# A change to a kernel

A Trainium2 kernel in raw Bass. Each change is traced through the code before it is run; then its result is given, and at the end why.

## The inputs

From the reference program:

~~~python
kernel_name = 'mk_xattn_ffn_d2_seqx_r4_218cd8'
~~~

The reference program's inputs, by name, type and shape:

~~~text
x: float32 [4, 1024, 256]
ctx_1024: float32 [4, 77, 256]
mask_SxS2_bk1: bool [1024, 77]
L0_xattn_W_q: float32 [256, 256]
L0_xattn_b_q: float32 [256]
L0_xattn_W_k: float32 [256, 256]
L0_xattn_b_k: float32 [256]
L0_xattn_W_v: float32 [256, 256]
L0_xattn_b_v: float32 [256]
L0_xattn_W_o: float32 [256, 256]
L0_xattn_b_o: float32 [256]
L0_ffn_Wg: float32 [256, 32]
L0_ffn_W1: float32 [32, 256, 128]
L0_ffn_W2: float32 [32, 128, 256]
L0_ffn_W3: float32 [32, 256, 128]
L0_ffn_Ws1: float32 [256, 256]
L0_ffn_Ws2: float32 [256, 256]
L0_ffn_Ws3: float32 [256, 256]
L1_xattn_Wq: float32 [256, 256]
L1_xattn_bq: float32 [256]
L1_xattn_Wk: float32 [256, 256]
L1_xattn_bk: float32 [256]
L1_xattn_Wv: float32 [256, 256]
L1_xattn_bv: float32 [256]
L1_xattn_We: float32 [256, 256]
L1_xattn_be: float32 [256]
L1_ffn_k0: bool [512, 1024]
L1_ffn_k1: bool [1024, 1024]
L1_ffn_k2: bool [1024, 256]
L1_ffn_s0: float32 []
L1_ffn_s1: float32 []
L1_ffn_s2: float32 []
~~~

## The kernel

This version passes the check below. Parts that the changes do not touch are left out, as marked.

~~~python
import math
from contextlib import ExitStack
import concourse.bass as bass
from concourse import mybir
F32, F32R = mybir.dt.float32, mybir.dt.float32r
BF16, F16 = mybir.dt.bfloat16, mybir.dt.float16
I32, U32, U8 = mybir.dt.int32, mybir.dt.uint32, mybir.dt.uint8
ALU = mybir.AluOpType
ACT = mybir.ActivationFunctionType
X_AXIS = mybir.AxisListType.X
ds = bass.ds
P = 128
BATCH, SEQ, D = 4, 1024, 256
KC = D // P
TOKENS = BATCH * SEQ
# ... lines 16 to 19 left out
BT = SEQ // P
HEADS, HD = 16, 16
KEYS, KPAD, KEYW = 77, 80, 78
GROUPS = 4
GROUP = P // GROUPS
HG = HEADS // GROUPS
HH = HEADS // 2
# ... lines 27 to 29 left out
SCALE = 1.0 / 4.0
# ... lines 31 to 41 left out
HALF = AHEAD // 2
# ... lines 43 to 55 left out
def below(t, k):
    return isinstance(t, int) and t < k
# ... lines 58 to 79 left out
def build(nc, a, out):
# ... lines 81 to 102 left out
    X = always("X", [P, TILES, D])
    ident = always("ident", [P, P])
    ident_b = always("ident_b", [P, P], BF16)
    ones = always("ones", [P, P])
    ones_b = always("ones_b", [P, P], BF16)
    before = always("before", [P, P], BF16)
    head_of_row = always("head_of_row", [P, HH])
    side_of_row = always("side_of_row", [P, 2])
    minus_ident = always("minus_ident", [P, P], F32R)
# ... lines 112 to 116 left out
    ctxT = always("ctxT", [P, KC, BATCH * KEYS])
    zero_row = always("zero_row", [P, 512])
    QT = always("QT", [P, KC, TOKENS])
    KB = always("KB", [P, BATCH, KC, 2, KEYW])
# ... lines 121 to 125 left out
    scale = always("scale", [P, 1])
    mask8 = B0[:].rearrange("p c n -> p (c n)").bitcast(BF16)[:, 0:SEQ // P * KEYS].rearrange("p (n k) -> p n k", k=KEYS)
    qt_flat = QT[:].rearrange("p c n -> p (c n)")
# ... lines 129 to 163 left out
    def by_group(W, c):
        return W[:, c, :].rearrange("p (r o w) -> p o r w", r=GROUPS, o=KC)
    def in_groups(W, c):
        return W[:, c, :].rearrange("p (o r w) -> p o r w", r=GROUPS, o=KC)
    def columns(sp, dst, row, loaded):
        turned = row.rearrange("(r o w) -> r w o", r=GROUPS, o=KC)
        with nc.allow_non_contiguous_dma(reason="one value of a bias to each partition"):
            for r in range(GROUPS):
                sp.dma_start(dst[r * GROUP:(r + 1) * GROUP, :], turned[r]).then_inc(loaded, 16)
# ... lines 173 to 183 left out
    class KeysValues:
        def __init__(self, st, carve, w, psK, psE):
            self.w, self.psK, self.psE = w, psK, psE
            self.wk, self.wv, self.WK = (carve(n, [P, KC, D]) for n in ("wk", "wv", "WK"))
            self.KT = carve("KT", [P, KC, BATCH, KEYS])
            self.VS = carve("VS", [KEYS, BATCH, HEADS, VW])
# ... lines 190 to 192 left out
            self.bv = carve("bv", [KEYS, D])
            self.v_top = space(st, "v_top", [KEYS, 1])
            self.v_ends = space(st, "v_ends", [KEYS, 2])
# ... lines 196 to 206 left out
        def load(self, sp):
# ... lines 208 to 210 left out
            sp.dma_start(self.bv, self.w["bv"].rearrange("(i n) -> i n", i=1).to_broadcast([KEYS, D])).then_inc(self.bv_in, 16)
        def store(self, sp):
            for b in range(BATCH):
                sp.wait_ge(self.v_out, b // 2 + 1)
                sp.dma_start(v_rows[b, :, 0:KEYS, :].rearrange("h k v -> k h v"),
# ... lines 216 to 225 left out
        def keys(self, pe):
            pe.wait_ge(self.k_ready, KC)
            for o in range(KC):
                for c in range(KC):
                    last = pe.matmul(self.psK[o][:, 0:BATCH * KEYS], self.WK[:, c, o * P:(o + 1) * P], ctxT[:, c, :],
                                     start=c == 0, stop=c == KC - 1)
                last.then_inc(self.k_done, 1)
        def keys_out(self, act):
            act.wait_ge(self.rows_in, 16 * GROUPS)
            for o in range(KC):
                act.wait_ge(self.k_done, o + 1)
                act.activation(self.KT[:, o], self.psK[o][:, 0:BATCH * KEYS].rearrange("p (b k) -> p b k", k=KEYS),
                               ACT.Identity, bias=self.bk[:, o:o + 1]).then_inc(self.k_out, 1)
        def values(self, pe):
            pe.wait_ge(self.v_in, 16)
            for b in range(BATCH):
                if b % 2 == 0:
                    pe.wait_ge(self.k_out, b // 2 + 1)
                dst = self.psK[b // 2][0:KEYS, b % 2 * D:(b % 2 + 1) * D]
                for c in range(KC):
                    last = pe.matmul(dst, ctxT[:, c, b * KEYS:(b + 1) * KEYS], self.wv[:, c, :], start=c == 0, stop=c == KC - 1)
                if b % 2:
                    last.then_inc(self.v_done, 1)
        def values_out(self, dve):
            dve.wait_ge(self.vs_blank, 1)
            dve.wait_ge(self.bv_in, 16)
            for h in range(2):
                dve.wait_ge(self.v_done, h + 1)
                dve.tensor_tensor(self.VS[:, 2 * h:2 * h + 2, :, 0:HD],
                                  self.psK[h][0:KEYS, :].rearrange("p (b h v) -> p b h v", b=2, v=HD),
                                  self.bv.rearrange("p (h v) -> p h v", v=HD).unsqueeze(1).to_broadcast(
                                      [KEYS, 2, HEADS, HD]), ALU.add).then_inc(self.v_out, 1)
        def blanks(self, eng):
            eng.memset(self.VS[:, :, :, HD:VW], 1.0).then_inc(self.vs_blank, 1)
            eng.memset(KB[:, :, :, :, KEYS:KEYW], 0.0)
        def place_keys(self, eng):
            for o in range(KC):
                eng.wait_ge(self.k_out, o + 1)
                for b in range(BATCH):
                    eng.tensor_tensor(
                        KB[:, b, o, :, 0:KEYS], self.KT[:, o, b].unsqueeze(1).to_broadcast([P, 2, KEYS]),
                        side_of_row[:].unsqueeze(2).to_broadcast([P, 2, KEYS]), ALU.mult)
        def place_values(self, eng):
            eng.wait_ge(self.v_back, 16 * BATCH)
            for c in range(PCH):
                last = eng.tensor_tensor(
                    self.VC[:, :, 3 * c:3 * c + 3], self.VR[:, :, c].unsqueeze(2).to_broadcast([P, BATCH, 3, VW]),
                    head_of_pair[:, c, HEAD0[c]:HEAD0[c] + 3].unsqueeze(1).unsqueeze(3).to_broadcast(
# ... lines 274 to 282 left out
        def turn_top(self, pe):
            pe.wait_ge(self.v_topped, 1)
            pe.transpose(self.psE[0:1, 0:KEYS], self.v_top[:], ident[0:KEYS, 0:KEYS]).then_inc(self.v_turned, 1)
        def power(self, dve):
            own = self.own
            dve.wait_ge(self.v_turned, 1)
            own.done(dve.tensor_reduce(self.v_max[:], self.psE[0:1, 0:KEYS], X_AXIS, ALU.max))
# ... lines 290 to 298 left out
        def scale(self, dve):
# ... lines 300 to 302 left out
        def high(self, act):
# ... lines 304 to 308 left out
            act.activation(v1[:, :, 0:HD], v[:, :, 0:HD], ACT.Identity, scale=v_scale[:, 0:1]).then_inc(self.v1_out, 1)
# ... lines 310 to 317 left out
    class Queries:
        def __init__(self, st, w):
# ... lines 320 to 324 left out
            self.shift = [space(st, "shift", [P, MT]) for _ in range(2)]
# ... lines 326 to 334 left out
        def power(self, pool, m):
# ... lines 336 to 338 left out
            pool.tensor_scalar(self.shift[m % 2][:], self.norm.mv[m % 2][:, :, 0], -1.0, None, ALU.mult)
            self.norm.power(pool, m, m % 2)
            pool.wait_ge(self.norm.rstd_ready, m + 1)
            pool.tensor_tensor(self.shift[m % 2][:], self.shift[m % 2][:], self.norm.rstd[m % 2][:],
# ... lines 343 to 351 left out
        def apply(self, act, m):
# ... lines 353 to 355 left out
            for t in range(MT):
                last = act.activation(self.XN[m % 2][:, t:t + 1, :], X[:, m * MT + t:m * MT + t + 1, :], ACT.Identity,
                                      bias=self.shift[m % 2][:, t:t + 1], scale=self.norm.rstd[m % 2][:, t:t + 1])
# ... lines 359 to 364 left out
        def out(self, act, m):
            if m == 0:
                act.wait_ge(self.bias_in, 16 * GROUPS)
            for o in range(KC):
                act.wait_ge(self.q_done, m * KC + o + 1)
                act.activation(QT[:, o, m * MW:(m + 1) * MW], self.psQ[:, o], ACT.Identity,
# ... lines 371 to 387 left out
    def front(w):
        st = ExitStack()
        q = Queries(st, w)
        ctx = space(st, "ctx", [KEYS, BATCH, D])
        mask_u = space(st, "mask_u", [P, SEQ // P, KEYS], U8)
        iota_i = space(st, "iota_i", [P, EXPERTS + 2], I32)
        pair_i = space(st, "pair_i", [P, TILES, TOPK], I32)
        zero_v = space(st, "zero_v", [BATCH * HEADS, (KPAD - KEYS) * VW])
# ... lines 396 to 401 left out
        with nc.Block() as block:
            @block.sync
            def _(sp):
# ... lines 405 to 415 left out
                sp.dma_start(v_rows[:, :, KEYS:KPAD, :].rearrange("b h k v -> (b h) (k v)"),
# ... lines 417 to 422 left out
            def _(pool):
# ... lines 424 to 428 left out
                ready.done(pool.affine_select(out=head_of_row[:], in_=ones[:, 0:HH], compare_op=ALU.is_ge,
                                              fill=0.0, base=0, pattern=[[-HD, HH]], channel_multiplier=1))
                ready.done(pool.affine_select(out=head_of_row[:], in_=head_of_row[:], compare_op=ALU.is_ge,
                                              fill=0.0, base=HD - 1, pattern=[[HD, HH]], channel_multiplier=-1))
# ... lines 433 to 436 left out
                pool.affine_select(out=ident_b[:], in_=ones[:], compare_op=ALU.is_equal, fill=0.0, base=0,
# ... lines 438 to 459 left out
            def _(dve):
# ... lines 461 to 468 left out
                for m in range(MACROS):
                    if m + 2 < MACROS:
                        stats(m + 2)
                    if m == 0:
# ... lines 473 to 476 left out
                        dve.tensor_scalar(minus_ident[:], ident[:], -1.0, None, ALU.mult)
# ... lines 478 to 482 left out
                    if m == 3:
                        kv.scale(dve)
                    if m == 4:
                        dve.wait_ge(mask_in, 16)
                        dve.tensor_scalar(mask8, mask_u[:], MASKED, None, ALU.mult)
# ... lines 488 to 490 left out
            def _(act):
                for c in range(KC):
                    act.wait_ge(ctx_turned, c + 1)
                    act.activation(ctxT[:, c, :].rearrange("p (b k) -> p b k", k=KEYS),
                                   q.psQ[:, c].rearrange("p (b k) -> p b k", b=BATCH)[:, :, 0:KEYS],
# ... lines 496 to 511 left out
            def _(pe):
                pe.wait_ge(ident_ready, 1)
                pe.wait_ge(ctx_in, 16)
                for c in range(KC):
                    for b in range(BATCH):
                        last = pe.transpose(q.psQ[:, c, b * P:b * P + KEYS], ctx[:, b, c * P:(c + 1) * P],
                                            ident[0:KEYS, 0:KEYS])
# ... lines 519 to 533 left out
        st = ExitStack()
        q = Queries(st, w)
        G = [space(st, "G", [P, MT, TOPK * D]) for _ in range(GBUFS)]
        fetched = [sem("fetched") for _ in range(GBUFS)]
        halves = [sem("halves") for _ in range(2)]
        summed, sum_own = sem("summed"), sem("sum_own")
        with nc.Block() as block:
            @block.sync
            def _(sp):
                def rows_of(m, lo, hi):
                    return y_rows[(m * MT + lo) * P * TOPK:(m * MT + hi) * P * TOPK, :].rearrange(
                        "(t p k) d -> p t (k d)", p=P, k=TOPK)
                def fetch(m):
                    if m >= GBUFS:
                        sp.wait_ge(summed, m - GBUFS + 1)
                    sp.dma_start(G[m % GBUFS][:], rows_of(m, 0, MT)).then_inc(fetched[m % GBUFS], 16)
                for h in range(2):
                    sp.dma_start(G[0][:, 2 * h:2 * h + 2, :], rows_of(0, 2 * h, 2 * h + 2)).then_inc(halves[h], 16)
                q.load(sp)
                for m in range(1, MACROS):
                    fetch(m)
            @block.gpsimd
            def _(pool):
                for m in range(MACROS):
                    q.power(pool, m)
            @block.vector
            def _(dve):
                own = Steps(dve, sum_own)
                def add_up(m, lo, hi):
                    x = X[:, m * MT + lo:m * MT + hi, :]
                    for k in range(TOPK):
                        own.done(dve.tensor_tensor(x, x, G[m % GBUFS][:, lo:hi, k * D:(k + 1) * D], ALU.add))
                for m in range(MACROS):
                    if m == 0:
                        for h in range(2):
                            dve.wait_ge(halves[h], 16)
                            add_up(0, 2 * h, 2 * h + 2)
                    else:
                        dve.wait_ge(fetched[m % GBUFS], 16 * (m // GBUFS if m % GBUFS == 0 else m // GBUFS + 1))
                        add_up(m, 0, MT)
                    dve.sem_inc(summed, 1)
                    q.stats(dve, m)
            @block.scalar
            def _(act):
                q.weights_high(act)
                q.apply(act, 0)
                q.high(act, 0)
                q.apply(act, 1)
                for m in range(MACROS):
                    if m + 1 < MACROS:
                        q.high(act, m + 1)
                    if m + 2 < MACROS:
                        q.apply(act, m + 2)
                    q.out(act, m)
            @block.tensor
            def _(pe):
                q.turn_in(pe, 0)
                for m in range(MACROS):
                    if m + 1 < MACROS:
                        q.turn_in(pe, m + 1)
                    q.products(pe, m)
        st.close()
    def attend(w, masked, clear_outputs, load_ahead, tail):
        st = ExitStack()
        PR = [space(st, "PR", [P, HEADS, KPAD]) for _ in range(2)]
        PHT = [space(st, "PHT", [P, PCH, P], F16) for _ in range(2)]
        PLT = [space(st, "PLT", [P, PCH, P], F16) for _ in range(2)]
        mx = [space(st, "mx", [P, HEADS], F32R) for _ in range(2)]
        rden = space(st, "rden", [P, HEADS])
        CX = [space(st, "CX", [P, HEADS, HD]) for _ in range(2)]
        CT = space(st, "CT", [P, KC, P])
        wo = space(st, "wo", [P, KC, D])
        bo = space(st, "bo", [P, D])
        psS = banks(st, "psS", [P, GROUPS, 512])
        psT = [banks(st, "psT", [P, 512]) for _ in range(2)]
        psO = banks(st, "psO", [P, 512])
        psM = banks(st, "psM", [P, 512])
        loaded, padded, scored, max_ready, shifted, expd, turned, hi_out, lo_out = (sem(s) for s in (
            "loaded", "padded", "scored", "max_ready", "shifted", "expd", "turned", "hi_out", "lo_out"))
        pv_done, rden_ready, normed, c_turned, c_out, y_done, added, biased, y_cleared, wo_scaled = (sem(s) for s in (
# ... lines 614 to 620 stand in the diff
            for t in range(TILES + 3):
# ... lines 622 to 628 stand in the diff
        tail.join(added, psS)
        with nc.Block() as block:
            @block.sync
            def _(sp):
                tail.sync(sp)
                sp.dma_start(wo[:], w["wo"].rearrange("(c p) n -> p c n", p=P)).then_inc(loaded, 16)
                sp.dma_start(bo[:], w["bo"].rearrange("(o n) -> o n", o=1).to_broadcast([P, D])).then_inc(loaded, 16)
                if load_ahead:
                    load_ahead(sp)
                if clear_outputs:
                    y_flat = y_rows.rearrange("(p n) d -> p (n d)", p=P)
                    width, n = zero_row[:].shape[1], 16
                    for i in range(0, TOKENS * TOPK * D // P, n * width):
                        sp.dma_start(y_flat[:, i:i + n * width].rearrange("p (n w) -> p n w", w=width),
                                     zero_row[:].unsqueeze(1).to_broadcast([P, n, width])).then_inc(y_cleared, 16)
                    sp.wait_ge(y_cleared, 16 * (TOKENS * TOPK * D // P // (n * width)))
            @block.gpsimd
            def _(pool):
                for u in range(2):
                    pool.memset(PR[u][:, :, KEYS:KPAD], 0.0).then_inc(padded, 1)
                pool.wait_ge(loaded, 32)
                for t in range(TILES):
                    pool.tensor_tensor(X[:, t:t + 1, :], X[:, t:t + 1, :], bo[:].unsqueeze(1),
                                       ALU.add).then_inc(biased, 1)
                for t in range(-4, 3):
                    tail.gpsimd(pool, t)
            @block.vector
            def _(dve):
                def maximum(t, u, h):
# ... lines 658 to 664 stand in the diff
                    dve.wait_ge(hi_out, NG * t + g + 1)
                    if g == 0 and not below(t, 2):
                        dve.wait_ge(pv_done, t - 1)
                    dve.tensor_tensor(PLT[u][:, lo:hi], piece(u, g), PHT[u][:, lo:hi], ALU.subtract).then_inc(lo_out, 1)
                def norm(t, u):
                    dve.wait_ge(pv_done, t + 1)
                    o = psO[:, 0:HEADS * VW].rearrange("p (h v) -> p h v", v=VW)
                    dve.reciprocal(rden[:], o[:, :, HD]).then_inc(rden_ready, 1)
                    dve.wait_ge(rden_ready, t + 1)
                    if not below(t, 2):
                        dve.wait_ge(c_turned, t - 1)
                    dve.tensor_tensor(CX[u][:], o[:, :, 0:HD], rden[:].unsqueeze(2).to_broadcast([P, HEADS, HD]),
                                      ALU.mult).then_inc(normed, 1)
                def residual(t):
                    dve.wait_ge(y_done, t + 1)
                    dve.wait_ge(biased, t + 1)
                    dve.tensor_tensor(X[:, t:t + 1, :], X[:, t:t + 1, :], psM[:, D:2 * D].unsqueeze(1),
                                      ALU.add).then_inc(added, 1)
                def body(t, u):
                    if ok(t - 2):
                        norm(t - 2, u)
                    if ok(t + 1):
                        maximum(t + 1, 1 - u, 0)
                        maximum(t + 1, 1 - u, 1)
                    if ok(t):
                        low(t, u, 0)
                    if ok(t - 3):
                        residual(t - 3)
                    if ok(t):
                        low(t, u, 1)
                        low(t, u, 2)
                for h in range(2):
                    maximum(0, 0, h)
                dve.wait_ge(loaded, 32)
                dve.tensor_scalar(wo[:], wo[:], v_scale[:, 1:2], None, ALU.mult).then_inc(wo_scaled, 1)
                steady(body, lambda t: tail.vector(dve, t - TILES))
            @block.scalar
            def _(act):
                def exps(t, u, h):
# ... lines 704 to 711 stand in the diff
                    if g == 0 and not below(t, 2):
                        act.wait_ge(pv_done, t - 1)
                    act.activation(PHT[u][:, lo:hi], piece(u, g), ACT.Copy).then_inc(hi_out, 1)
                def context_out(t):
                    act.wait_ge(c_turned, t + 1)
                    if not below(t, 1):
                        act.wait_ge(y_done, t)
                    act.activation(CT[:], psM[:, 0:D].rearrange("p (c q) -> p c q", q=P), ACT.Copy).then_inc(c_out, 1)
                def body(t, u):
                    if ok(t):
                        high(t, u, 0)
                        high(t, u, 1)
                    if ok(t + 1):
                        exps(t + 1, 1 - u, 0)
                        exps(t + 1, 1 - u, 1)
                    if ok(t):
                        high(t, u, 2)
                    if ok(t - 2):
                        context_out(t - 2)
                act.wait_ge(padded, 2)
                for h in range(2):
                    exps(0, 0, h)
# ... lines 734 to 765 stand in the diff
                    lo, hi = CHUNKS[g]
                    for c in range(lo, hi):
                        last = pe.transpose(piece(u, g)[:, c - lo], flat[:, c * P:(c + 1) * P], ident[:])
                    last.then_inc(turned, 1)
                def values(t, u):
                    b = t // BT
                    if not below(t, 1):
                        pe.wait_ge(normed, t)
                    pe.wait_ge(lo_out, NG * t + NG)
                    for c in range(PCH):
                        for part, vs in ((PHT[u], (V1, V2)), (PLT[u], (V1,))):
                            for v in vs:
                                last = pe.matmul(
                                    psO[:, HEAD0[c] * VW:(HEAD0[c] + 3) * VW], part[:, c], v[:, b, c, :],
                                    start=c == 0 and part is PHT[u] and v is V1,
                                    stop=c == PCH - 1 and part is PLT[u], skip_group_check=True)
                    last.then_inc(pv_done, 1)
                def turn_context(t, u):
                    pe.wait_ge(normed, t + 1)
                    if not below(t, 1):
                        pe.wait_ge(added, t)
                    for c in range(KC):
                        last = pe.transpose(psM[:, c * P:(c + 1) * P],
                                            CX[u][:].rearrange("p h v -> p (h v)")[:, c * P:(c + 1) * P], ident[:])
                    last.then_inc(c_turned, 1)
                def project(t):
                    if below(t, 1):
                        pe.wait_ge(wo_scaled, 1)
                    pe.wait_ge(c_out, t + 1)
                    for c in range(KC):
                        last = pe.matmul(psM[:, D:2 * D], CT[:, c], wo[:, c, :], start=c == 0, stop=c == KC - 1)
# ... lines 797 to 803 stand in the diff
                    if ok(t - 3):
                        project(t - 3)
                    if from_end(t, TILES, 1):
                        tail.tensor(pe, t - TILES)
                    if ok(t + 1):
                        shift(t + 1, 1 - u, 0)
                        shift(t + 1, 1 - u, 1)
                    if ok(t):
                        turn_probs(t, u, 2)
                    if ok(t - 2):
# ... lines 814 to 820 stand in the diff
                    body(t, t % 2)
        st.close()
    class Chosen:
        def __init__(self, make):
            self.mx, self.sm, self.rs = (make(n, [P, MT]) for n in ("mx", "sm", "rs"))
            self.top = make("top", [P, MT, 8])
            self.idx = make("idx", [P, MT, 8], U32)
            self.idf = make("idf", [P, MT, TOPK])
            self.hot = make("hot", [P, MT, TOPK, EXPERTS], BF16)
            self.chosen = make("chosen", [P, MT, EXPERTS], BF16)
        def shift(self, dve, own, psL, dl, shifted):
            own.done(dve.tensor_reduce(self.mx, psL, X_AXIS, ALU.max))
            dve.tensor_tensor(dl, psL, self.mx.unsqueeze(2).to_broadcast([P, MT, EXPERTS]),
                              ALU.subtract).then_inc(shifted, 1)
        def pick(self, dve, own, el, sc):
            own.done(dve.tensor_reduce(self.sm, el, X_AXIS, ALU.add))
            own.done(dve.reciprocal(self.rs, self.sm))
            own.done(dve.tensor_tensor(sc, el, self.rs.unsqueeze(2).to_broadcast([P, MT, EXPERTS]), ALU.mult))
            for t in range(MT):
                last = dve.max(self.top[:, t, :], sc[:, t, :])
            own.done(last)
            for t in range(MT):
                last = dve.max_index(self.idx[:, t, :], self.top[:, t, :], sc[:, t, :])
            own.done(last)
            own.done(dve.tensor_copy(self.idf, self.idx[:, :, 0:TOPK]))
            own.done(dve.tensor_tensor(
                self.hot, self.idf.unsqueeze(3).to_broadcast([P, MT, TOPK, EXPERTS]),
                expert_id[:].unsqueeze(1).unsqueeze(1).to_broadcast([P, MT, TOPK, EXPERTS]), ALU.is_equal))
        def mark(self, dve, picked):
            with nc.allow_low_precision("zeros and ones"):
                dve.tensor_reduce(self.chosen, self.hot.rearrange("p t k e -> p t e k"), X_AXIS,
                                  ALU.add).then_inc(picked, 1)
    def all_logits(pe, psL, XT, wg, done):
        for t in range(MT):
            for c in range(KC):
                last = pe.matmul(psL[:, t, :], XT[:, c, t * P:(t + 1) * P], wg[:, c, :], start=c == 0, stop=c == KC - 1)
        last.then_inc(done, 1)
    class Tail:
        def __init__(self, norm, XN, name):
            self.norm, self.XN = norm, XN
            self.xn_ready, self.turned = sem(f"{name}_xn_ready"), sem(f"{name}_turned")
        def join(self, added, psS):
            self.added, self.psX = added, psS[:, 0:KC, :]
            self.psL = psS[:, KC, 0:MT * EXPERTS].rearrange("p (t e) -> p t e", e=EXPERTS)
        def sync(self, sp):
            pass
        def gpsimd(self, pool, t):
            if t in (-3, -2):
                self.norm.power(pool, t + 3, t + 3)
        def statistics(self, dve, t):
            if t in (-4, -3):
                dve.wait_ge(self.added, (t + 5) * MT)
                self.norm.stats(dve, t + 4, t + 4)
            if t == -2:
                self.norm.apply(dve, 0, 0, self.XN, self.xn_ready)
        def turn_first(self, pe):
            pe.wait_ge(self.xn_ready, 1)
            turn(pe, self.XN, self.psX).then_inc(self.turned, 1)
    class RouteTail(Tail):
        def __init__(self, norm):
            in_b1, in_b2, spare = carver(b1_flat), carver(b2_flat), carver(qt_flat[:, SPARE_QUERIES:])
            def make(name, shape, dt=F32):
                if dt is BF16:
                    return spare(name, shape[:-1] + [shape[-1] // 2]).bitcast(BF16)
                return spare(name, shape, dt)
            super().__init__(norm, in_b1("XC", [P, MT, D]), "gate")
            in_b1("HS", [P, KC, MW])
            in_b1("prod", [P, MT, TOPK, EXPERTS])
            self.pos, self.pen, self.dl, self.el, self.sc = (
                in_b1(n, [P, MT, EXPERTS]) for n in ("pos", "pen", "dl", "el", "sc"))
            in_b2("w2", [P, KC, D])
            self.wg = in_b2("wg", [P, KC, EXPERTS])
            self.XT = spare("XT", [P, KC, MW])
            self.first = Chosen(make)
            self.gate_in, self.xt_out, self.l_done, self.l_shift, self.l_exp, self.chosen_s, self.own_s = (
                sem(n) for n in ("gate_in", "gate_xt_out", "gate_l_done", "gate_l_shift", "gate_l_exp", "gate_chosen",
                                 "gate_own"))
            self.own = None
        def sync(self, sp):
            sp.dma_start(self.wg, a["wg"].rearrange("(c p) n -> p c n", p=P)).then_inc(self.gate_in, 16)
        def vector(self, dve, t):
            self.statistics(dve, t)
            if t == 0:
                self.own = Steps(dve, self.own_s)
                dve.wait_ge(self.l_done, 1)
                self.first.shift(dve, self.own, self.psL, self.dl, self.l_shift)
            if t == 1:
                dve.wait_ge(self.l_exp, 1)
                self.first.pick(dve, self.own, self.el, self.sc)
                self.first.mark(dve, self.chosen_s)
        def scalar(self, act, t):
# ... lines 912 to 914 left out
            if t == 0:
                act.wait_ge(self.l_shift, 1)
                act.activation(self.el, self.dl, ACT.Exp).then_inc(self.l_exp, 1)
# ... lines 918 to 941 left out
    def route(norm, tail, counts, plan_all, own_f, next_w, load_down):
# ... lines 943 to 973 left out
        picks = [tail.first] + [later[m % 2] for m in range(1, MACROS)]
# ... lines 975 to 987 left out
        with nc.Block() as block:
# ... lines 989 to 1029 left out
            def _(dve):
# ... lines 1031 to 1036 left out
                def gate(m, u):
                    dve.wait_ge(l_done, m + 1)
                    picks[m].shift(dve, own, psL, dl, l_shift)
# ... lines 1040 to 1044 left out
                def place(m, u):
# ... lines 1046 to 1048 left out
                    own.done(dve.tensor_tensor(pos, psC[:, 0:MT, :], counts[:].unsqueeze(1).to_broadcast(
# ... lines 1050 to 1054 left out
                    own.done(dve.scalar_tensor_tensor(
                        out=pos, in0=expert_id[:].unsqueeze(1).to_broadcast([P, MT, EXPERTS]), scalar=float(REGION),
                        in1=pos, op0=ALU.mult, op1=ALU.add))
                    own.done(dve.tensor_tensor(prod, picks[m].hot, pos.unsqueeze(2).to_broadcast(
# ... lines 1059 to 1066 left out
                def plan():
# ... lines 1068 to 1080 left out
                    own.done(dve.tensor_tensor(le[:], ends[k][:].unsqueeze(1).to_broadcast([P, 2, EXPERTS]),
                                               tile_id[:].unsqueeze(2).to_broadcast([P, 2, EXPERTS]), ALU.is_le))
                    own.done(dve.tensor_tensor(lew[:], le[:], ntile[:].unsqueeze(1).to_broadcast([P, 2, EXPERTS]), ALU.mult))
# ... lines 1084 to 1111 left out
                def body(m, u):
# ... lines 1113 to 1123 left out
                    if m == TOP_AT + 1:
                        kv.scale(dve)
# ... lines 1126 to 1150 left out
            def _(act):
# ... lines 1152 to 1157 left out
                def exps(m):
                    act.wait_ge(l_shift, m + 1)
                    act.activation(el, dl, ACT.Exp).then_inc(l_exp, 1)
# ... lines 1161 to 1271 left out
    def experts(W13, W2, w_loaded, plan_all, own_f, binary):
        st = ExitStack()
        XG = space(st, "XG", [P, AHEAD, ROW])
        mine = [space(st, "mine", [P, HALF, TOPK]) for _ in range(2)]
        both = [space(st, "both", [P, HALF, 2, TOPK]) for _ in range(2)]
# ... lines 1277 to 1295 left out
        with nc.Block() as block:
# ... lines 1297 to 1325 left out
            def _(act):
                def turned_out(j, v):
                    act.wait_ge(turned, j + 1)
                    if not below(j, 2):
# ... lines 1330 to 1333 left out
                def body(j, u, g):
                    act.wait_ge(h_done, j + 1)
                    if not below(j, 2):
# ... lines 1337 to 1345 left out
            def _(dve):
                own = Steps(dve, meta_own, META_STEPS)
                def meta(j, h, g):
                    rows = XG[:, h * HALF:(h + 1) * HALF, :]
# ... lines 1350 to 1352 left out
                    own.done(dve.tensor_tensor(mine[h][:], rows[:, :, D:D + TOPK],
                                               own_f[:, ds(j, HALF)].unsqueeze(2).to_broadcast([P, HALF, TOPK]),
                                               ALU.is_equal))
                    own.done(dve.tensor_tensor(both[h][:], rows[:, :, D + TOPK:].rearrange("p t (b k) -> p t b k", b=2),
                                               mine[h][:].unsqueeze(2).to_broadcast([P, HALF, 2, TOPK]), ALU.mult))
                    own.done(dve.tensor_reduce(to_gate[h][:], both[h][:], X_AXIS, ALU.add))
                    if not below(j, AHEAD):
# ... lines 1360 to 1369 left out
                def body(j, u, g):
                    if u % HALF == 2:
                        meta(j - 2, u // HALF, g)
                    if not below(j, 1):
                        v = (u + 1) % 2
                        dve.wait_ge(h_turned, j)
                        if not below(j, 3):
# ... lines 1377 to 1379 left out
                    if not below(j, 2):
                        dve.wait_ge(h_turned, j - 1)
                    dve.tensor_tensor(HB[u % 2][:], SG[u % 2][:], psH[u % 2][:, HID:], ALU.mult).then_inc(h_out, 1)
                    if not below(j, 2):
                        y_store(j - 2, (u - 2) % AHEAD, None if below(j, AHEAD + 2) else (g if u >= 2 else g - 1))
# ... lines 1385 to 1395 left out
            def _(pe):
                pe.wait_ge(w_loaded[0], w_loaded[1])
                def turn_x(j, u, g):
                    pe.wait_ge(gathered[u], g * 16 + 16)
                    if not below(j, 2):
# ... lines 1401 to 1409 left out
                def up(j, v, e):
                    pe.wait_ge(xt_out, j + 1)
                    if not below(j, 2):
# ... lines 1413 to 1417 left out
                def turn_h(j, v):
                    pe.wait_ge(h_out, j + 1)
                    if not below(j, 2):
                        pe.wait_ge(ht_out, j - 1)
                    pe.transpose(psT[v][:], HB[v][:], ident[:]).then_inc(h_turned, 1)
                def down(j, v, e):
                    pe.wait_ge(ht_out, j + 1)
                    if not below(j, 2):
# ... lines 1426 to 1430 left out
                def body(j, u, g):
# ... lines 1432 to 1434 left out
                    if not below(j, 1):
                        turn_h(j - 1, (u + 1) % 2)
                    if not below(j, 2):
# ... lines 1438 to 1446 left out
    class BinaryWeights:
# ... lines 1448 to 1459 left out
        def load_first(self, sp):
            for n in range(3):
                sp.dma_start(self.s3[:, n:n + 1], a[f"s{n}"].rearrange("(o n) -> o n", o=1).to_broadcast(
# ... lines 1463 to 1468 left out
        def lines(self, dve):
# ... lines 1470 to 1479 left out
            own.done(dve.tensor_tensor(scale[:], size[:, 0:1], size[:, 1:2], ALU.mult))
            own.done(dve.tensor_scalar(scale[:], scale[:], self.s3[:, 2:3], 1.0 / SHRINK, ALU.mult, ALU.mult))
            dve.tensor_scalar(self.shrunk[:, 0:1], twice[:, 1:2], SHRINK, None, ALU.mult)
            dve.tensor_scalar(self.shrunk[:, 1:2], sign[:, 1:2], -SHRINK, None, ALU.mult).then_inc(self.lines_s, 1)
        def difference(self, dve, i):
            c, n = i // 2, slice(i % 2 * self.PIECE, (i % 2 + 1) * self.PIECE)
# ... lines 1486 to 1488 left out
        def convert(self, act, i):
            c, n = i // 2, slice(i % 2 * self.PIECE, (i % 2 + 1) * self.PIECE)
            if i == 0:
                act.wait_ge(self.lines_s, 1)
            if c < FC:
                act.activation(B1[:, c, n], self.k1[:, c, n], ACT.Identity, scale=self.shrunk[:, 0:1],
                               bias=self.shrunk[:, 1:2]).then_inc(self.w1_out, 1)
            elif c < FC + KC:
                c -= FC
                act.wait_ge(self.diff_s, i - 2 * FC + 1)
                act.activation(B0[:, c, n], B0[:, c, n], ACT.Copy, scale=self.small[3][:, 0:1])
            else:
                c = 2 * (i - 2 * (FC + KC))
                act.activation(B2[:, c:c + 2, :], self.k2[:, c:c + 2, :], ACT.Identity, scale=self.line[:, 0:1],
                               bias=self.line[:, 1:2])
    def ffn(norm, XN, XH, XL, W0, W1, W2, scale):
# ... lines 1505 to 1515 left out
        with nc.Block() as block:
            @block.gpsimd
            def _(pool):
                every(pool, MACROS, lambda m, u, g: None if below(m, 2) else norm.power(pool, m, u))
            @block.vector
            def _(dve):
# ... lines 1522 to 1529 left out
                def finish(m, u, g):
# ... lines 1531 to 1533 left out
                    dve.scalar_tensor_tensor(out=OUT[u][:], in0=psB[:], scalar=scale[:, 0:1],
# ... lines 1535 to 1537 left out
                def body(m, u, g):
# ... lines 1539 to 1541 left out
                    if not below(m, 1):
                        finish(m - 1, 1 - u, None if below(m, 3) else (g if u else g - 1))
# ... lines 1544 to 1555 left out
            def _(act):
# ... lines 1557 to 1559 left out
                def relu_high(m, layer, o):
                    k = layer * FC + o
                    act.wait_ge(done, m * G + k + 1)
                    if layer == 1 and not below(m, 1):
# ... lines 1564 to 1575 left out
            def _(pe):
                def free(m, k):
                    if k >= 4:
                        pm, pk = m, k - 4
                    elif below(m, 1):
# ... lines 1581 to 1596 left out
                def turn_in(m):
                    pe.wait_ge(xn_ready, m + 1)
                    if not below(m, 1):
                        pe.wait_ge(x_lo, m)
                    turn(pe, XN, psX).then_inc(turned, 1)
                def rows_out(m):
                    if not below(m, 1):
# ... lines 1604 to 1636 left out
    with whole:
# ... lines 1638 to 1663 left out
        last = ExitStack()
# ... lines 1665 to 1669 left out
        ffn(norm, XN, XH, XL, B0, B1, B2, scale)
# ... lines 1671 to 1699 left out
~~~

## The check

Each version is built for the chip and then run in the instruction-level simulator with its race detector on. The run must end, and the outputs must be finite and agree with the reference within bounds. A version can fail by a data race, a semaphore race, a deadlock, NaN or inf, wrong values, a read of memory that it has not written, or a refusal by the build. The simulator fills memory that was never written with NaN and refuses most reads of bytes that still belong to an earlier tile. The race detector takes semaphore waits and drains, with what follows from them, as order. Queue order serves between TensorE's matmuls and transposes, except in the row-tile case below; on another engine it does not order a compute instruction's write after an earlier compute instruction's read, whatever the distance. It also counts as data races, when nothing orders them, two engines on one PSUM bank and 32-partition quadrant, reads included; two matmuls from different row tiles of one tiling mode into one bank and quadrant; and two Pool instructions in which different Q7 cores both read or both write the same 16 partitions, the cores being counted from each operand's start partition. A wait on an engine's compute instruction covers its earlier compute instructions. Most reads of SBUF or PSUM bytes last written under another tensor's name are refused, padding included.

## Change 1, to the kernel above

~~~diff
--- before.py
+++ after.py
@@ -614,7 +614,7 @@
             "pv_done", "rden_ready", "normed", "c_turned", "c_out", "y_done", "added", "biased", "y_cleared", "wo_scaled"))
         CHUNKS = ((0, 4), (4, 8), (8, PCH))
         NG = len(CHUNKS)
-        GW = HG * KEYW
+        HW = HG // 2 * KEYW
         def ok(t):
             return not isinstance(t, int) or 0 <= t < TILES
         def steady(body, beside):
@@ -622,7 +622,7 @@
                 body(t, t % 2)
                 beside(t)
         def half(h):
-            return psS[:, 2 * h:2 * h + 2, 0:GW].rearrange("p r (j k) -> p r j k", k=KEYW)[:, :, :, 0:KEYS]
+            return psS[:, :, h * HW:(h + 1) * HW].rearrange("p r (j k) -> p r j k", k=KEYW)[:, :, :, 0:KEYS]
         def piece(u, g):
             lo, hi = CHUNKS[g]
             return psT[(u + g) % 2][:, 0:(hi - lo) * P].rearrange("p (c q) -> p c q", q=P)
@@ -658,7 +658,7 @@
                     dve.wait_ge(scored, 2 * t + h + 1)
                     if h == 0 and not below(t, 2):
                         dve.wait_ge(shifted, 2 * t - 2)
-                    m = mx[u][:, h * HH:(h + 1) * HH].rearrange("p (r j) -> p r j", r=2)
+                    m = mx[u][:, h * HH:(h + 1) * HH].rearrange("p (r j) -> p r j", r=GROUPS)
                     dve.tensor_reduce(m, half(h), X_AXIS, ALU.max).then_inc(max_ready, 1)
                 def low(t, u, g):
                     lo, hi = CHUNKS[g]
@@ -704,8 +704,8 @@
                     act.wait_ge(shifted, 2 * t + h + 1)
                     if h == 0 and not below(t, 2):
                         act.wait_ge(turned, NG * (t - 1))
-                    act.activation(PR[u][:, h * HH:(h + 1) * HH, 0:KEYS].rearrange("p (r j) k -> p r j k", r=2), half(h),
-                                   ACT.Exp, scale=SCALE).then_inc(expd, 1)
+                    act.activation(PR[u][:].rearrange("p (r h j) k -> p h r j k", r=GROUPS, h=2)[:, h, :, :, 0:KEYS],
+                                   half(h), ACT.Exp, scale=SCALE).then_inc(expd, 1)
                 def high(t, u, g):
                     lo, hi = CHUNKS[g]
                     act.wait_ge(turned, NG * t + g + 1)
@@ -734,32 +734,31 @@
                 steady(body, lambda t: tail.scalar(act, t - TILES))
             @block.tensor
             def _(pe):
-                def scores(t, u):
+                def scores(t, c):
                     b = t // BT
                     if not below(t, 1):
-                        pe.wait_ge(expd, 2 * t)
+                        pe.wait_ge(expd, 2 * t + c - 1)
                     if masked:
                         for r in range(GROUPS):
-                            pe.matmul(psS[:, r, 0:GW].rearrange("p (j k) -> p j k", k=KEYW)[:, :, 0:KEYS], ident_b[:],
-                                      mask8[:, t % BT:t % BT + 1, :].to_broadcast([P, HG, KEYS]),
-                                      start=True, stop=False, skip_group_check=True)
-                    for c in range(KC):
-                        for r in range(GROUPS):
-                            rows = slice(r * GROUP, (r + 1) * GROUP)
-                            last = pe.matmul(psS[:, r, c * 2 * KEYW:(c + 1) * 2 * KEYW], QT[rows, c, t * P:(t + 1) * P],
-                                             KB[rows, b, c].rearrange("p j k -> p (j k)"), start=c == 0 and not masked,
-                                             stop=False, skip_group_check=True)
-                            if c == KC - 1 and r % 2:
-                                last.then_inc(scored, 1)
+                            pe.matmul(psS[:, r, c * HW:(c + 1) * HW].rearrange("p (j k) -> p j k", k=KEYW)[:, :, 0:KEYS],
+                                      ident_b[:], mask8[:, t % BT:t % BT + 1, :].to_broadcast([P, HG // 2, KEYS]),
+                                      start=c == 0, stop=False, skip_group_check=True)
+                    for r in range(GROUPS):
+                        rows = slice(r * GROUP, (r + 1) * GROUP)
+                        last = pe.matmul(psS[:, r, c * HW:(c + 1) * HW], QT[rows, c, t * P:(t + 1) * P],
+                                         KB[rows, b, c].rearrange("p j k -> p (j k)"), start=c == 0 and not masked,
+                                         stop=False, skip_group_check=True)
+                    last.then_inc(scored, 1)
                 def shift(t, u, h):
                     pe.wait_ge(max_ready, 2 * t + h + 1)
-                    for r in (2 * h, 2 * h + 1):
-                        last = pe.matmul(psS[:, r, 0:GW].rearrange("p (j k) -> p j k", k=KEYW), minus_ident[:],
-                                         mx[u][:, r * HG:(r + 1) * HG].unsqueeze(2).to_broadcast([P, HG, KEYW]),
-                                         start=False, stop=True, skip_group_check=True)
+                    for r in range(GROUPS):
+                        first = h * HH + r * (HG // 2)
+                        last = pe.matmul(psS[:, r, h * HW:(h + 1) * HW].rearrange("p (j k) -> p j k", k=KEYW),
+                                         minus_ident[:], mx[u][:, first:first + HG // 2].unsqueeze(2).to_broadcast(
+                                             [P, HG // 2, KEYW]), start=False, stop=True, skip_group_check=True)
                     last.then_inc(shifted, 1)
                 def turn_probs(t, u, g):
-                    pe.wait_ge(expd, 2 * t + (1 if g == 0 else 2))
+                    pe.wait_ge(expd, 2 * t + 2)
                     if not (below(t, 1) and g < 2):
                         pe.wait_ge(lo_out, NG * t + g - 1)
                     flat = PR[u][:].rearrange("p h k -> p (h k)")
@@ -797,7 +796,8 @@
                     last.then_inc(y_done, 1)
                 def body(t, u):
                     if ok(t + 1):
-                        scores(t + 1, 1 - u)
+                        scores(t + 1, 0)
+                        scores(t + 1, 1)
                     if ok(t):
                         turn_probs(t, u, 0)
                         turn_probs(t, u, 1)
@@ -814,7 +814,8 @@
                         turn_context(t - 2, u)
                     if ok(t - 1):
                         values(t - 1, 1 - u)
-                scores(0, 0)
+                for c in range(KC):
+                    scores(0, c)
                 for h in range(2):
                     shift(0, 0, h)
                 for t in range(TILES + 3):
~~~

### Trace

1. The hunks, in order.
 - `GW` (4·78 = 312) goes; `HW = HG // 2 * KEYW` = 2·78 = 156 arrives.
 - `half(h)` turns from banks 2h and 2h+1, columns 0:312, into all four psS banks, columns h·156:(h+1)·156.
 - `maximum` splits its eight mx values as r=4, j=2.
 - `exps` writes PR through `(r h j)` with h picked.
 - `scores(t, c)` handles one column half over four banks, with wait `expd >= 2t + c - 1` and one `scored` increment per call.
 - `shift` covers four banks in one column half.
 - `turn_probs` waits `expd >= 2t + 2` for every g.
 - `body` and the prologue call scores twice.

2. Shapes of `half`. psS is [P, 4, 512] fp32, so each r is one 2 KiB bank. `psS[:, :, 0:156]` rearranged with k=78 gives [P, 4, 2, 78], cut to [P, 4, 2, 77]. The mx target is 8 values as [P, 4, 2], which agrees. Three free dims on the input are no more than before, and VectorE may read fp32 PSUM. Legal.

3. Does head order survive? Scores put heads (r, c, j) in bank r at column c·156 + j·78, so the head is 4r + 2c + j. PR is [P, 16, 80]; `"p (r h j) k -> p h r j k"` with r=4, h=2 gives head 4r + 2h + j, the same. mx now stores (h, r, j) at 8h + 2r + j, and shift reads `first = h * HH + r * (HG // 2)` = 8h + 2r, two values. Writer and reader agree, and nothing else printed reads this mx.

4. Accumulation bits. For c=0, unmasked, `start=c == 0 and not masked` sets the first-matmul flag on bank r and clears the whole bank's bits. Columns 156:312 then have clear bits, so the c=1 matmul with start False overwrites. Masked: the mask matmul of c=0 starts, and that of c=1 has start False and lands on clear bits, so it overwrites; the score matmuls then add on the 77 columns and overwrite the 78th. The Trainium skill's PSUM page states exactly this behaviour on trn2 for clear bits. The values are right if the order is right. Bank r always gets row tile r, so row tiles do not meet in one bank through the score matmuls.

5. Semaphore counts. `scored`: scores(t,0) takes it to 2t+1, scores(t,1) to 2t+2; maximum waits 2t+h+1. `max_ready`, `shifted` and `expd` still rise by two a tile. scores(1,0) waits expd ≥ 1 and scores(1,1) waits expd ≥ 2. For t=10 the values are 19 and 20. exps(9,0) gives 19 and exps(9,1) gives 20.

6. Can the waits form a cycle? The ACT body(t) issues high(t,0), high(t,1), exps(t+1,0), exps(t+1,1), high(t,2). The PE body(t) issues scores(t+1,·), turn_probs(t,0) and (t,1), then shift(t+1,·). scores(t+1,1) needs expd 2t+2, which comes from exps(t,1) in ACT body(t-1), fed by shift(t,1) in PE body(t-1). turn_probs(t,0) needs the same 2t+2, already met. At t=0 the prologue supplies both. No cycle appears; between prologue and body the chain is forward only.

7. Bank sharing at tile 0. PE issues scores(0,0): banks 0 to 3, columns 0:156, then `last.then_inc(scored, 1)`. Next on the queue is scores(0,1), with no wait, since `below(t, 1)` skips it. It writes banks 0 to 3, columns 156:312, all 128 partitions. DVE has `dve.wait_ge(scored, 2 * t + h + 1)` = 1 for maximum(0,0,0), which reads `half(0)` in banks 0 to 3. Is there something between scores(0,1) and that read? DVE waits only for 1, which is met before scores(0,1) starts. PE waits for nothing from DVE until shift(0,0) at max_ready 1. So a TensorE write and a VectorE read sit on the same four banks and all four quadrants, unordered. Disjoint columns do not help: the skill's PSUM page says another address in the same bank and quadrant still collides and raises an error. In the masked case the c=1 mask matmuls are in the same window.

8. The old layout for comparison. half(0) was banks 0 and 1. The first `scored` increment came at r=1 in c=1, after which PE wrote only banks 2 and 3. The bank split closed the overlap; the column split has no such separation.

9. Shift against the second maximum, tile 0. shift(0,0) waits max_ready ≥ 1 and writes banks 0 to 3, columns 0:156. maximum(0,0,1) reads columns 156:312 of the same banks after scored ≥ 2. DVE runs it after the first maximum, and its completion gives max_ready 2, which shift(0,0) does not await. A second unordered pair.

10. Exponentials. exps(0,0) waits shifted ≥ 1 and reads banks 0 to 3; shift(0,1) waits max_ready ≥ 2 and writes banks 0 to 3. PE does not wait for expd there. A TensorE write against a ScalarE read, unordered. exps(t,0) may also meet maximum(t,1) on DVE: shifted 2t+1 implies only max_ready 2t+1, so a ScalarE read and a VectorE read share banks too.

11. Middle trip, t=10: scores(10,0) waits expd ≥ 19, that is exps(9,0). exps(9,1) may still read columns 156:312 of all four banks. Do PE's preceding waits cover it? turn_probs(8,2) waits expd ≥ 18, turn_context(7) waits normed 8 and values(8) waits lo_out 27. low(8,2) follows hi_out 27, and high(8,2) stands after exps(9,1) on the ACT queue: body(8) issues exps(9,0), exps(9,1), then high(8,2). values(8) belongs to body(9), though, after scores(10,0); body(8) ends with values(7), lo_out 24. So the wait does not cover exps(9,1), and this pair is open too.

12. Last trip and tail. The tail reuses psS through `psX`; the lines for `tail.tensor` and `from_end` are left out, so nothing is claimed there. PR's old readers are still covered by `turned >= NG*(t-1)` at h=0, and the later expd wait in turn_probs covers both halves, needed now that each half reaches all heads.

13. Ranking. Numbers, shapes and counts hold, and no deadlock is found. The bank pair of step 7 has no ordering on any schedule and is met already in the prologue; steps 9 to 11 add more on every tile. The race detector counts two engines on one bank and quadrant as a data race, so that is the forecast failure.

Verdict before the run: it fails with a data race (chance of passing: 2 in 100).

### Result

The version failed with a data race.

~~~text
PsumBankConflict: PSUM bank conflict (core 0): DVE READ(psS_155) and the earlier PE WRITE(psS_155) both use PSUM bank 0, partitions 0-31, and nothing orders them: the earlier instruction is PE instruction #127 and engine DVE is only synchronized with PE instructions through #126.
Prior Instruction I-1900 :  PE Matmult out=[dt.float32@psS_155_set+156:[[2048, 128], [78, 2], [1, 77]]] in=[dt.bfloat16@B0_22_set:[[2048, 128], [0, 2], [1, 77]], dt.bfloat16@ident_b_3_set:[[128, 128], [1, 128]]] start_tensor_calc=False stop_tensor_calc=False tile_size=(128, 128) tile_position=(0, 0) 
Current Instruction I-720 : DVE TensorReduce wait:S[scored_162]>=1 out=[dt.float32r@mx_147_set:[[16, 128], [1, 8]]] in=[dt.float32@psS_155_set:[[2048, 128], [512, 4], [78, 2], [1, 77]]] op=AluOpType.max axis=AxisListType.X  update:S[max_ready_163]++1
~~~

## Why change 1 failed

Another version passed the same check. Against the failing version (the hunks that bear on the fault; 3 others are left out):

~~~diff
--- before.py
+++ after.py
@@ -614,7 +614,7 @@
             "pv_done", "rden_ready", "normed", "c_turned", "c_out", "y_done", "added", "biased", "y_cleared", "wo_scaled"))
         CHUNKS = ((0, 4), (4, 8), (8, PCH))
         NG = len(CHUNKS)
-        HW = HG // 2 * KEYW
+        GW = HG * KEYW
         def ok(t):
             return not isinstance(t, int) or 0 <= t < TILES
         def steady(body, beside):
@@ -622,7 +622,7 @@
                 body(t, t % 2)
                 beside(t)
         def half(h):
-            return psS[:, :, h * HW:(h + 1) * HW].rearrange("p r (j k) -> p r j k", k=KEYW)[:, :, :, 0:KEYS]
+            return psS[:, 2 * h:2 * h + 2, 0:GW].rearrange("p r (j k) -> p r j k", k=KEYW)[:, :, :, 0:KEYS]
         def piece(u, g):
             lo, hi = CHUNKS[g]
             return psT[(u + g) % 2][:, 0:(hi - lo) * P].rearrange("p (c q) -> p c q", q=P)
@@ -734,31 +734,34 @@
                 steady(body, lambda t: tail.scalar(act, t - TILES))
             @block.tensor
             def _(pe):
-                def scores(t, c):
+                def scores(t, u):
                     b = t // BT
-                    if not below(t, 1):
-                        pe.wait_ge(expd, 2 * t + c - 1)
                     if masked:
                         for r in range(GROUPS):
-                            pe.matmul(psS[:, r, c * HW:(c + 1) * HW].rearrange("p (j k) -> p j k", k=KEYW)[:, :, 0:KEYS],
-                                      ident_b[:], mask8[:, t % BT:t % BT + 1, :].to_broadcast([P, HG // 2, KEYS]),
-                                      start=c == 0, stop=False, skip_group_check=True)
-                    for r in range(GROUPS):
-                        rows = slice(r * GROUP, (r + 1) * GROUP)
-                        last = pe.matmul(psS[:, r, c * HW:(c + 1) * HW], QT[rows, c, t * P:(t + 1) * P],
-                                         KB[rows, b, c].rearrange("p j k -> p (j k)"), start=c == 0 and not masked,
-                                         stop=False, skip_group_check=True)
-                    last.then_inc(scored, 1)
+                            if t and r % 2 == 0:
+                                pe.wait_ge(expd, 2 * t - 1 + r // 2)
+                            pe.matmul(psS[:, r, 0:GW].rearrange("p (j k) -> p j k", k=KEYW)[:, :, 0:KEYS], ident_b[:],
+                                      mask8[:, t % BT:t % BT + 1, :].to_broadcast([P, HG, KEYS]),
+                                      start=True, stop=False, skip_group_check=True)
+                    elif t:
+                        pe.wait_ge(expd, 2 * t)
+                    for c in range(KC):
+                        for r in range(GROUPS):
+                            rows = slice(r * GROUP, (r + 1) * GROUP)
+                            last = pe.matmul(psS[:, r, c * 2 * KEYW:(c + 1) * 2 * KEYW], QT[rows, c, t * P:(t + 1) * P],
+                                             KB[rows, b, c].rearrange("p j k -> p (j k)"), start=c == 0 and not masked,
+                                             stop=False, skip_group_check=True)
+                            if c == KC - 1 and r % 2:
+                                last.then_inc(scored, 1)
                 def shift(t, u, h):
                     pe.wait_ge(max_ready, 2 * t + h + 1)
-                    for r in range(GROUPS):
-                        first = h * HH + r * (HG // 2)
-                        last = pe.matmul(psS[:, r, h * HW:(h + 1) * HW].rearrange("p (j k) -> p j k", k=KEYW),
-                                         minus_ident[:], mx[u][:, first:first + HG // 2].unsqueeze(2).to_broadcast(
-                                             [P, HG // 2, KEYW]), start=False, stop=True, skip_group_check=True)
+                    for r in (2 * h, 2 * h + 1):
+                        last = pe.matmul(psS[:, r, 0:GW].rearrange("p (j k) -> p j k", k=KEYW), minus_ident[:],
+                                         mx[u][:, r * HG:(r + 1) * HG].unsqueeze(2).to_broadcast([P, HG, KEYW]),
+                                         start=False, stop=True, skip_group_check=True)
                     last.then_inc(shifted, 1)
                 def turn_probs(t, u, g):
-                    pe.wait_ge(expd, 2 * t + 2)
+                    pe.wait_ge(expd, 2 * t + (1 if g == 0 else 2))
                     if not (below(t, 1) and g < 2):
                         pe.wait_ge(lo_out, NG * t + g - 1)
                     flat = PR[u][:].rearrange("p h k -> p (h k)")
@@ -814,8 +817,7 @@
                         turn_context(t - 2, u)
                     if ok(t - 1):
                         values(t - 1, 1 - u)
-                for c in range(KC):
-                    scores(0, c)
+                scores(0, 0)
                 for h in range(2):
                     shift(0, 0, h)
                 for t in range(TILES + 3):
~~~

The masked prologue issues `scores(0, 0)` and then `scores(0, 1)`. In each call the new layout writes all four banks of psS, in one column half. `last.then_inc(scored, 1)` in the c=0 call gives `scored` 1. The DVE's `maximum(0, 0, 0)` waits for just that (`S[scored_162]>=1`) and reads `half(0)`, which lies in the first 156 columns of every bank (two runs of 77).

The next PE instruction is #127, the c=1 mask matmul at `psS_155_set+156` in bank 0. `if not below(t, 1)` skips the wait at t=0, and the DVE is synchronized with PE only through #126. Columns are disjoint, but bank and quadrant are the same. The deciding rule, stated in the check and in the Trainium skill's PSUM page, goes by bank and 32-partition quadrant, not by address.

The repair makes `half(h)` two whole banks, `psS[:, 2 * h:2 * h + 2, 0:GW]`. It also gives one `scores` call whose first `scored` increment comes at c=1, r=1, after every write to banks 0 and 1; what follows goes to banks 2 and 3. That is a cure, not a silencing.

A chip would be exposed too: the PSUM page reports a collision error, and mostly wrong data for the reader, when such accesses overlap in time. Whether they would overlap here is not run.

The trace in hindsight. The forecast was right. Step 7 decided it, naming the queue order, the `scored` wait of 1 and the c=1 mask matmuls that the message prints.

Step 11 is false where it lists "turn_context(7) waits normed 8" among the waits preceding `scores(10, 0)`: both calls stand in body(9), the scores first. The one before it is `turn_context(6)`, which waits `normed` 7. The pair stays open all the same.

Step 12 is false in "each half reaches all heads": a half writes 8 of 16, two in each group of four.

The further pairs of steps 9 to 11 follow from the code but no message names them; the passing version lacks them: its halves lie in separate banks, and for step 11 its `scores` also waits for `expd` 2t before it writes banks 2 and 3, which `exps(t-1, 1)` reads. Step 12 leaves the tail to left-out lines.

To carry over. When a PSUM tile worked on by several engines is re-split from whole banks to column ranges across the same banks, recheck every semaphore hand-off by bank and quadrant, starting with what the producer issues right after the increment.
